# A change to a kernel

A Trainium2 kernel in raw Bass. Each change is traced through the code before it is run; then its result is given, and at the end why.

## The inputs

From the reference program:

~~~python
kernel_name = 'mk_perceiver_d2_seqx_r4_be4b20'
~~~

The reference program's inputs, by name, type and shape:

~~~text
x: float32 [1, 256, 512]
ctx_512: float32 [1, 4096, 128]
L0_xattn_Wq: float32 [512, 512]
L0_xattn_Wkv_expand: float32 [1024, 128]
L0_xattn_Wout: float32 [512, 512]
L0_attn_Wq: float32 [512, 512]
L0_attn_bq: float32 [512]
L0_attn_Wk: float32 [128, 512]
L0_attn_bk: float32 [128]
L0_attn_Wv: float32 [128, 512]
L0_attn_bv: float32 [128]
L0_attn_Wo: float32 [512, 512]
L0_attn_bo: float32 [512]
L0_attn_qn_w: float32 [32]
L0_attn_kn_w: float32 [32]
L0_attn_scale: float32 []
L0_ffn_router_w: float32 [32, 512]
L0_ffn_w_gate: float32 [32, 512, 192]
L0_ffn_w_up: float32 [32, 512, 192]
L0_ffn_w_down: float32 [32, 192, 512]
L1_xattn_Wq: float32 [2048, 512]
L1_xattn_w_kc_q: float32 [16, 128, 384]
L1_xattn_w_kc_kv: float32 [16, 128, 128]
L1_xattn_W_qr: float32 [16, 384, 64]
L1_xattn_W_kr: float32 [16, 128, 64]
L1_xattn_Wo: float32 [512, 2048]
L1_attn_W_in: float32 [512, 2320]
L1_attn_conv_w: float32 [4, 1280]
L1_attn_conv_b: float32 [1280]
L1_attn_dt_bias: float32 [16]
L1_attn_A_log: float32 [16]
L1_attn_D: float32 [16]
L1_attn_norm_scale: float32 [1024]
L1_attn_W_out: float32 [1024, 512]
L1_ffn_w_gate_up: float32 [2816, 512]
L1_ffn_w_down: float32 [512, 1408]
~~~

## The kernel

This version passes the check below. Parts that the changes do not touch are left out, as marked.

~~~python
from contextlib import ExitStack
import concourse.bass as bass
from concourse import mybir
P = 128
D = 512
KT = D // P
T = 256
NT = T // P
CD = 128
L = 4096
NH, HD = 16, 32
KVH = 4
HALF = HD // 2
WINDOW = 64
CAUSAL = 3 * P
KEYS = (slice(0, P), slice(P, 3 * P))
QKV = (NH + 2 * KVH) * HD
LN_EPS, RMS_EPS = 1e-5, 1e-8
NEG = -1e30
NE, TOPK, FI = 32, 8, 192
XH, XK, XQ, XR = 16, 128, 384, 64
QT = XQ // P
LEFT = P // 2
CH = 512
NCH = L // CH
DI, DS, SH, HP, CONV = 1024, 128, 16, 64, 4
XBC = DI + 2 * DS
CT = XBC // P
IT = DI // P
DIN = DI + XBC + SH
FF = 1408
GT, DT, FT = 2 * FF // P, D // P, FF // P
FC = FF // 4
FR = FC // (2 * FF // P)
QMAX, QEPS = 127.0, 1e-8
ROUND = 1.5 * 2 ** 23
RB1, RB2 = 2 * FF // XH, D // XH
BLOCKS = KT * GT + FT * DT
BG = 8
STORES = 16 * (KT + DT + 2)
PAIRS = NE // 2
# ... lines 42 to 44 left out
ALU = mybir.AluOpType
ACT = mybir.ActivationFunctionType
AX = mybir.AxisListType
class Chain:
    def __init__(self, engine, sem):
        self.engine, self.sem, self.n, self.base = engine, sem, 0, 0
    def __call__(self, instruction):
        instruction.then_inc(self.sem, 1)
        self.n += 1
        self.engine.wait_ge(self.sem, self.base + self.n)
class Marks:
    def __init__(self, sem, **counts):
        self.sem, self.before, n = sem, {}, 0
        for name, count in counts.items():
            self.before[name] = n
            n += count
    def at(self, name, k):
        return self.before[name] + k
def perceiver(nc, a, out):
    ctx = ExitStack()
    with ctx:
        def sb(name, shape, dt=F32, at=ctx):
            return at.enter_context(nc.sbuf_tensor(name, shape, dt))
        def sem(name):
            return ctx.enter_context(nc.semaphore(name))
        PS = ctx.enter_context(nc.psum_tensor("PS", [P, 8, 512], F32))
# ... lines 71 to 80 left out
        early = ExitStack()
        kvr = sb("kvr", [P, L // P, CD], F32, early)
        xH = sb("xH", [P, KT, T], F32R, early)
        xL = sb("xL", [P, KT, T], F32R, early)
# ... lines 85 to 89 left out
        CC = 8
        arena = ExitStack()
        A = lambda n, s, d=F32: sb(n, s, d, arena)
# ... lines 93 to 98 left out
        sm = A("sm", [P, 2, 4, CAUSAL]); pr = A("pr", [P, 2, 4, CAUSAL])
        nmx = A("nmx", [P, 2, NT, 4]); sums = A("sums", [P, NT, NH]); rec = A("rec", [P, NT, NH])
        PT = A("PT", [P, 4, 3, P])
# ... lines 102 to 121 left out
        w_rows = nc.dram_tensor("w_rows", [NE, T], F32)
        arena.close()
        arena = ExitStack()
        kvH, kvL = (A(n, [P, L // P, CD], F32R) for n in ("kvH", "kvL"))
        kvTH, kvTL = (A(n, [P, L], F32R) for n in ("kvTH", "kvTL"))
        qp = A("qp", [P, XH, T])
# ... lines 128 to 143 left out
        blocks = nc.dram_tensor("blocks", [P, BLOCKS, P], BF16)
        s_rows = nc.dram_tensor("s_rows", [2 * FF + D], F32)
# ... lines 146 to 160 left out
        after = A("after", [P, P]); upto = A("upto", [P, T]); gm = A("gm", [P, 3 * P])
# ... lines 162 to 180 left out
        q_ps = sem("q_ps"); q_ready = sem("q_ready")
        s_ps = sem("s_ps"); s_masked = sem("s_masked"); max_ready = sem("max_ready"); p_ready = sem("p_ready")
        pT_ps = sem("pT_ps"); pT_even = sem("pT_even"); pT_odd = sem("pT_odd"); o_ps = sem("o_ps")
        on_ready = sem("on_ready"); oT_ps = sem("oT_ps"); oT_ready = sem("oT_ready"); proj_ps = sem("proj_ps")
# ... lines 185 to 192 left out
        wT_ps = sem("wT_ps"); wT_ready = sem("wT_ready"); w_stored = sem("w_stored")
        kvT_ps = sem("kvT_ps"); kvTH_ready = sem("kvTH_ready"); kvTL_ready = sem("kvTL_ready"); kvH_ready = sem("kvH_ready"); kvL_ready = sem("kvL_ready")
        qtab_in = sem("qtab_in")
        wqX_in, kcq_in, wr2_in, wo2_in = ([sem(f"{n}{b}") for b in range(2)] for n in ("wqX_in", "kcq_in", "wr2_in", "wo2_in"))
# ... lines 197 to 221 left out
        def wait(eng, s, value):
            if not (isinstance(value, int) and value <= 0):
                eng.wait_ge(s, value)
        def pairs(eng, step, first=1):
            for i in range(first):
                for b in range(2):
                    step(2 * i + b, i, b)
            with eng.Fori(first, PAIRS // 2 - 1) as i:
                for b in range(2):
                    step(i * 2 + b, i, b)
            for b in range(2):
                step(PAIRS - 2 + b, PAIRS // 2 - 1, b)
        block = ctx.enter_context(nc.Block())
        def ctx_chunk(sp, c):
            rows = slice(c * CC * P, (c + 1) * CC * P)
            sp.dma_start(craw[:, c % 2], a["ctx"][rows].rearrange("(t p) d -> p t d", p=P)).then_inc(ctx_in[c % 2], 16)
            sp.dma_start(ccos[:, c % 2], a["cosK"][rows].rearrange("(t p) d -> p t d", p=P)).then_inc(ctx_in[c % 2], 16)
            sp.dma_start(csin[:, c % 2], a["sinK"][rows].rearrange("(t p) d -> p t d", p=P)).then_inc(ctx_in[c % 2], 16)
        @block.sync
        def _(sp):
# ... lines 242 to 260 left out
            def expert_weights(n, i, b):
                wait(sp, d_ready, n - 1)
                wait(sp, wL_ready, 2 * n - 2)
                sp.dma_start(rawG[:, b], a["wg"][n]).then_inc(raw_in[b], 16)
                sp.dma_start(rawU[:, b], a["wu"][n]).then_inc(raw_in[b], 16)
                sp.dma_start(rawD[:, b], a["wd"][n]).then_inc(raw_in[b], 16)
# ... lines 267 to 272 left out
            def token_weights(n, i, b):
                wait(sp, hw_ready, n - 1)
                for m in range(2):
                    sp.dma_start(wb[:, b, m], w_rows[2 * n + m].partition_broadcast(P)).then_inc(wb_in[b], 16)
                    sp.dma_start(wb[64 * m:64 * m + 64, b, 2], w_rows[2 * n + m].partition_broadcast(64)).then_inc(wb_in[b], 16)
# ... lines 278 to 291 left out
            def load_wq(n, i, b):
                sp.dma_start(wqX[:, b], a["wqX"][n].rearrange("p (k n) -> p k n", k=KT)).then_inc(wqX_in[b], 16)
            def load_kcq(n, i, b):
                sp.dma_start(kcq[:, b], a["kcq"][n]).then_inc(kcq_in[b], 16)
            def load_rank(n, i, b):
                sp.dma_start(wqr[:, b], a["wqr"][n].rearrange("p (k n) -> p k n", k=QT)).then_inc(wr2_in[b], 16)
                sp.dma_start(wkr[:, b], a["wkr"][n]).then_inc(wr2_in[b], 16)
# ... lines 299 to 305 left out
            def head_loads(n, i, b):
                if not (isinstance(n, int) and n + 2 >= XH):
                    sp.wait_ge(p1_done, n + 1)
                    load_wq(n + 2, i + 1, b)
                if not (isinstance(n, int) and (n + 1 >= XH or n == 0)):
                    sp.wait_ge(p2_done, n)
                    load_kcq(n + 1, i + b, 1 - b)
                if not (isinstance(n, int) and n < 2):
                    sp.wait_ge(p4_done, n - 2)
                    load_rank(n - 1, i + b - 1, 1 - b)
# ... lines 316 to 318 left out
            def load_out(n, b):
                sp.dma_start(kcv[:, b], a["kcv"][n]).then_inc(wo2_in[b], 16)
                sp.dma_start(woX[:, b], a["woX"][n]).then_inc(wo2_in[b], 16)
            sp.wait_ge(qp_ready, XH)
            def load_rows(n):
                sp.dma_start(wrow1[:], a["w1"].rearrange("(n p j) d -> n p j d", n=XH, j=2)[n]).then_inc(wrow_in, 16)
                for t in range(DT):
                    sp.dma_start(wrow2[t * (RB2 // DT):(t + 1) * (RB2 // DT)], a["w2"].rearrange("(n r t) d -> n t r d", n=XH, t=DT)[n][t]).then_inc(wrow_in, 16)
            def rows1(n, k):
                return blocks[:, k * GT:(k + 1) * GT].rearrange("(n r) t d -> n r (t d)", n=XH)[n]
            def rows2(n, t):
                return blocks[:, KT * GT:].rearrange("(n r) (m t) d -> n t r m d", n=XH, t=DT)[n][t]
            scales1 = s_rows[0:2 * FF].rearrange("(n p j) -> n p j", n=XH, j=2)
            scales2 = s_rows[2 * FF:].rearrange("(n p j) -> n p j", n=XH, j=1)
            def store_rows(n):
                for k in range(KT):
                    sp.dma_start(rows1(n, k), wint1[:, :, k * P:(k + 1) * P]).then_inc(wint_stored, 16)
                for t in range(DT):
                    sp.dma_start(rows2(n, t), wint2[t * (RB2 // DT):(t + 1) * (RB2 // DT)].rearrange("p (m d) -> p m d", d=P)).then_inc(wint_stored, 16)
                sp.dma_start(scales1[n], wscale[:, 0:2]).then_inc(wint_stored, 16)
                sp.dma_start(scales2[n], wscale[0:RB2, 2:3]).then_inc(wint_stored, 16)
            for b in range(2):
                load_out(b, b)
            load_rows(0)
            sp.wait_ge(kvL_ready, 1)
            sp.dma_start(win[:], a["win"].rearrange("(k p) n -> p k n", p=P)).then_inc(win_in, 16)
            def out_loads(n, i, b):
                last = isinstance(n, int) and n + 1 >= XH
                sp.wait_ge(wint_ready, n + 1)
                if not last:
                    load_rows(n + 1)
                store_rows(n)
                if not (isinstance(n, int) and (n == 0 or last)):
                    sp.wait_ge(oX_ps, n * NT)
                    load_out(n + 1, 1 - b)
# ... lines 354 to 373 left out
        def _(pool):
# ... lines 375 to 380 left out
            def rstd(k):
                pool.wait_ge(ln_var, k + 1)
                pool.tensor_tensor(ln_rs[:], ln_ve[:], mhalf[:], ALU.pow).then_inc(ln_rstd, 1)
# ... lines 384 to 388 left out
            for q in range(NT):
                ins = pool.affine_select(out=maskB[:, KEYS[q]], in_=maskA[:, KEYS[q]], compare_op=ALU.is_ge, fill=NEG, base=WINDOW - q * P,
                                         pattern=[[1, (q + 1) * P]], channel_multiplier=-1)
            ins.then_inc(consts_ready, 1)
            for c in range(L // P // CC):
                b = c % 2
                pool.wait_ge(ctx_in[b], 48 * (c // 2 + 1))
                dst = kvr[:, c * CC:(c + 1) * CC, :]
                def pair(t):
                    return t.rearrange("p t (i two) -> p t i two", two=2)
                def tab(t, lo, hi):
                    return t[:, :, lo:hi].unsqueeze(3).broadcast_to([P, CC, hi - lo, 2])
                pool.tensor_tensor(pair(crot[:, :, 0:64]), pair(craw[:, b, :, 64:128]), tab(csin[:, b], 0, 32), ALU.mult).then_inc(pool_step, 1)
                pool.tensor_tensor(pair(crot[:, :, 64:128]), pair(craw[:, b, :, 0:64]), tab(csin[:, b], 32, 64), ALU.mult).then_inc(pool_step, 1)
                step.n += 2
                step(pool.tensor_tensor(pair(dst), pair(craw[:, b]), tab(ccos[:, b], 0, 64), ALU.mult))
                ins = pool.tensor_tensor(dst, dst, crot[:], ALU.add)
                step(ins)
                pool.sem_inc(ctx_used, 1)
                if c == 1:
                    rstd(1)
            rstd(2)
            def split_down(n, i, b):
                pool.wait_ge(dH_ready, n + 1)
                pool.tensor_tensor(dL[:, b].rearrange("p m n -> p (m n)"), rawD[:, b], dH[:, b].rearrange("p m n -> p (m n)").bitcast(F32),
                                   ALU.subtract).then_inc(d_ready, 1)
            def pool_pair(n, i, b):
                pool.wait_ge(hu_ready, n + 1)
                pool.wait_ge(wb_in[b], (i + 1) * 64)
                wait(pool, hL_ready, n)
                pool.tensor_tensor(hw[:], hu[:], wb[:, b], ALU.mult).then_inc(hw_ready, 1)
                if not (isinstance(n, int) and n == PAIRS - 1):
                    split_down(n + 1, i + b, 1 - b)
            split_down(0, 0, 0)
            pairs(pool, pool_pair)
            rstd(3)
            def round_rows(n, i, b):
                pool.wait_ge(winv_ready, n + 1)
                pool.tensor_tensor(wrow1[:], wrow1[:], winv[:, 0:2].unsqueeze(2).broadcast_to([RB1 // 2, 2, D]), ALU.mult).then_inc(wdiv_ready, 1)
                pool.tensor_scalar(wrow2[:], wrow2[:], winv[0:RB2, 2:3], ROUND, ALU.mult, ALU.add)
                pool.wait_ge(wdiv_ready, n + 1)
                pool.tensor_tensor(wrow1[:], wrow1[:], rounding[0:RB1 // 2].unsqueeze(2).broadcast_to([RB1 // 2, 2, D]), ALU.add).then_inc(wrnd_ready, 1)
                pool.wait_ge(wrnd_ready, n + 1)
                wait(pool, wint_stored, n * STORES)
                pool.tensor_tensor(wint1[:], wrow1[:], rounding[0:RB1 // 2].unsqueeze(2).broadcast_to([RB1 // 2, 2, D]), ALU.subtract)
                pool.tensor_tensor(wint2[:], wrow2[:], rounding[0:RB2, 0:1].broadcast_to([RB2, FF]), ALU.subtract).then_inc(wint_ready, 1)
            step(pool.memset(rounding[:], ROUND))
            pairs(pool, round_rows)
            rstd(4)
            step(pool.memset(after[:], 1.0))
            pool.affine_select(out=after[:], in_=after[:], compare_op=ALU.is_gt, fill=0.0, base=0, pattern=[[-1, P]],
                               channel_multiplier=1).then_inc(ssm_consts, 1)
            step(pool.memset(upto[:], 1.0))
            pool.affine_select(out=upto[:], in_=upto[:], compare_op=ALU.is_ge, fill=0.0, base=0, pattern=[[1, T]],
                               channel_multiplier=-1).then_inc(ssm_consts, 1)
            pool.tensor_copy(identb[:], ident[:]).then_inc(identb_ready, 1)
            step(pool.memset(ones[:], 1.0))
            step(pool.memset(xp[:, :, 0:CONV - 1], 0.0))
            pool.sem_inc(ssm_consts, 1)
            pool.wait_ge(ssm_dve.sem, ssm_dve.at("a", 1))
            pool.wait_ge(ssm_consts, 3)
            avh = av[:].transpose([0, 2, 1])
            def pool_ssm(n, i, b):
                wait(pool, d_ps, n - 1)
                pool.tensor_tensor(ua[:, b, 0:2], after[:].unsqueeze(1).broadcast_to([P, 2, P]),
                                   avh[:, n].unsqueeze(2).broadcast_to([P, NT, P]), ALU.mult)
                pool.tensor_tensor(ua[:, b, 2], ones[:], avh[:, n, 1:2].broadcast_to([P, P]), ALU.mult).then_inc(ua_ready, 1)
# ... lines 456 to 465 left out
                pool.wait_ge(late_act.sem, late_act.at("sgF", n + 1))
                pool.tensor_tensor(hF[:, n // 4, (n % 4) * FC:(n % 4 + 1) * FC].rearrange("p (r t) -> p t r", t=GT),
                                   sgF[:, n % 2].rearrange("p (t r) -> p t r", t=GT), us[:, n % 2].rearrange("p (t r) -> p t r", t=GT),
                                   ALU.mult).then_inc(hF_ready, 1)
        @block.scalar
        def _(act):
            act.wait_ge(kvA_ps, 1)
            act.activation(kTA[:], PS[:, 0:2, :].rearrange("p b (h t) -> p (b h) t", t=T), ACT.Copy).then_inc(kvA_ready, 1)
            act.activation(vA[:], PS[:, 2:4, :], ACT.Copy).then_inc(kvA_ready, 1)
            for k in range(2):
                act.wait_ge(xnT_ps, k + 1)
                act.activation(xnT[:], PS[:, 0:2, :].rearrange("p b (h t) -> p (b h) t", t=T), ACT.Copy).then_inc(xnT_ready, 1)
                if k == 0:
                    act.wait_ge(q_ps, 1)
                    act.activation(qTA[:], PS[:, 4:6, :].rearrange("p b (h t) -> p (b h) t", t=T), ACT.Copy).then_inc(q_ready, 1)
                else:
                    for q in range(NT):
                        act.wait_ge(msq, q + 1)
                        act.activation(ms[:, q], ms[:, q], ACT.Sqrt).then_inc(rms_ready, 1)
                    act.wait_ge(qkT_ps, 1)
                    act.activation(qkT[:, 0:4, :], PS[:, 4:6, :].rearrange("p b (h t) -> p (b h) t", t=T), ACT.Copy).then_inc(qkT_ready, 1)
                    act.activation(qkT[:, 4, :], PS[:, 6, 0:T], ACT.Copy).then_inc(qkT_ready, 1)
                def exps(t):
                    act.wait_ge(max_ready, 4 * k + t + 1)
                    for j in range(4):
                        for q in range(NT):
                            ins = act.activation(pr[:, t % 2, j, KEYS[q]], sm[:, t % 2, j, KEYS[q]], ACT.Exp,
                                                 bias=nmx[:, t % 2, q, j:j + 1], accum_out=sums[:, q, 4 * t + j:4 * t + j + 1])
                    ins.then_inc(p_ready, 1)
                exps(0)
                for t in range(4):
                    for j in (1, 3):
                        act.wait_ge(pT_ps, 16 * k + 4 * t + j + 1)
                        act.activation(PT[:, j], PS[:, 5, 0:3 * P].rearrange("p (b t) -> p b t", t=P), ACT.Copy).then_inc(pT_odd, 1)
                    if t < 3:
                        exps(t + 1)
                act.wait_ge(oT_ps, k + 1)
                act.activation(oT[:], PS[:, 0:2, :].rearrange("p b (h t) -> p (b h) t", t=T), ACT.Copy).then_inc(oT_ready, 1)
            act.wait_ge(xnT_ps, 3)
            src = PS[:, 0:2, :].rearrange("p b (h t) -> p (b h) t", t=T)
            act.activation(xnT[:], src, ACT.Copy).then_inc(xnT_ready, 1)
            act.wait_ge(xnT_ready, 3)
            act.activation(xH[:], xnT[:], ACT.Copy).then_inc(xH_ready, 1)
            def split_gate_up(n, i, b):
                act.wait_ge(raw_in[b], (i + 1) * 48)
                wait(act, gu_done, n - 1)
                act.activation(gH[:, b].rearrange("p k m n -> p (k m n)"), rawG[:, b], ACT.Copy).then_inc(wH_ready, 1)
                act.activation(uH[:, b].rearrange("p k m n -> p (k m n)"), rawU[:, b], ACT.Copy).then_inc(wH_ready, 1)
                wait(act, down_done, n - 1)
                act.activation(dH[:, b].rearrange("p m n -> p (m n)"), rawD[:, b], ACT.Copy).then_inc(dH_ready, 1)
            def act_pair(n, i, b):
                if not (isinstance(n, int) and n == PAIRS - 1):
                    split_gate_up(n + 1, i + b, 1 - b)
                if isinstance(n, int) and n == 0:
                    act.wait_ge(wT_ps, 1)
                    act.activation(wT[:], PS[0:NE, 7, 0:T], ACT.Copy).then_inc(wT_ready, 1)
                act.wait_ge(gu_done, n + 1)
                wait(act, hu_ready, n)
                act.activation(sg[:], PS[:, 3 * b:3 * b + 3, 0:T], ACT.Silu).then_inc(sg_ready, 1)
                act.wait_ge(hw_ready, n + 1)
                wait(act, down_done, n - 1)
                act.activation(hH[:, b], hw[:], ACT.Copy).then_inc(hH_ready, 1)
            split_gate_up(0, 0, 0)
            act.wait_ge(lmax_ready, 1)
            for t in range(NT):
                ins = act.activation(ex[:, t], PS[:, 6, t * NE:(t + 1) * NE], ACT.Exp, bias=lmx[:, t:t + 1])
            ins.then_inc(ex_ready, 1)
            pairs(act, act_pair)
            act.wait_ge(x_done, 3)
            act.activation(kvH[:], kvr[:], ACT.Copy).then_inc(kvH_ready, 1)
            for c in range(NCH):
                act.wait_ge(kvT_ps, c + 1)
                act.activation(kvTH[:, c * CH:(c + 1) * CH], PS[:, c % 4, :], ACT.Copy).then_inc(kvTH_ready, 1)
            act.wait_ge(xnT_ps, 4)
            act.activation(xnT[:], PS[:, 4:6, :].rearrange("p b (h t) -> p (b h) t", t=T), ACT.Copy).then_inc(xnT_ready, 1)
            def act_head(n, i, b):
                if not (isinstance(n, int) and n + 1 >= XH):
                    act.wait_ge(p1_done, n + 2)
                    wait(act, p2_done, n)
                    act.activation(qh[:, 1 - b], PS[:, 1 - b, 0:T], ACT.Copy).then_inc(qh_ready, 1)
                if not (isinstance(n, int) and n < 2):
                    low_rank(n - 2)
            def low_rank(n):
                act.wait_ge(p3_done, n + 1)
                wait(act, p4_done, n)
                act.activation(qr[:], PS[0:XR, 6, 0:T], ACT.Copy).then_inc(qr_ready, 1)
                act.wait_ge(p4_done, n + 1)
                act.activation(qp[:, n], PS[:, 7, 0:T], ACT.Copy).then_inc(qp_ready, 1)
            act.wait_ge(p1_done, 1)
            act.activation(qh[:, 0], PS[:, 0, 0:T], ACT.Copy).then_inc(qh_ready, 1)
            pairs(act, act_head, 2)
            low_rank(XH - 2)
            low_rank(XH - 1)
            def stage_query(n, b):
                act.activation(qsH[:, b], qp[:, n], ACT.Copy).then_inc(qsH_ready, 1)
            def exps_of(n, b, c):
                for q in range(NT):
                    if c == 0:
                        act.wait_ge(nm_ready, n * NT + (q + 1))
                    at = sp_[:, q, c * CH:(c + 1) * CH]
                    act.activation(at, at, ACT.Exp, bias=nmX[:, b, q:q + 1], accum_out=csum[:, b, q, c:c + 1]).then_inc(exp_done, 1)
            def context_out(n, b):
                act.wait_ge(v_done, n * NCH + NCH)
                act.activation(cT[:, b], PS[:, 6, 0:T], ACT.Copy).then_inc(cT_ready, 1)
            def values_out(n, b):
                act.wait_ge(vX_ps, n + 1)
                act.activation(vT[:, b], PS[:, 7, 0:T], ACT.Copy).then_inc(vX_ready, 1)
# ... lines 573 to 617 left out
            def act_ssm(n, i, b):
                act.wait_ge(d_ps, n + 1)
                wait(act, mh_ready, n - 1)
                act.activation(decay[:, b], PS[:, 6 + b, 0:3 * P], ACT.Exp).then_inc(decay_ready, 1)
# ... lines 622 to 626 left out
            for t in range(NT):
                act.wait_ge(late_dve.sem, late_dve.at("y", t + 1))
                ins = act.activation(xdt[:, t], y[:, t], ACT.Square, accum_out=ss[:, t:t + 1])
            ins.then_inc(late_act.sem, 1)
            for m in range(IT):
                act.wait_ge(late_pe.sem, late_pe.at("yT", m // 4 + 1))
# ... lines 633 to 638 left out
            def integers(t):
                act.wait_ge(hr_ready, t + 1)
                act.activation(hq[:, t], hr[:, t], ACT.Copy, bias=-ROUND).then_inc(hq_ready, 1)
# ... lines 642 to 645 left out
                act.activation(sgF[:, n % 2], gs[:, n % 2], ACT.Silu, scale=sx[:, n // 4:n // 4 + 1]).then_inc(late_act.sem, 1)
                if n == 6:
                    integers(0)
            for t in range(NT):
                if t:
                    integers(t)
                act.wait_ge(late_pe.sem, late_pe.at("hqT", t + 1))
                act.activation(hqT[:, :, t * P:(t + 1) * P], PSb[:, 6 - 2 * t:8 - 2 * t, :].rearrange("p b n -> p (b n)")[:, 0:FF].rearrange("p (k t) -> p k t", t=P),
                               ACT.Copy).then_inc(hqT_ready, 1)
        @block.vector
        def _(dve):
            step = Chain(dve, dve_step)
            def layer_norm(k, stats=True):
                if stats:
                    for t in range(NT):
                        ins = dve.bn_stats(ln_st[:, t, :], x[:, t, :])
                    step(ins)
                for t in range(NT):
                    ins = dve.bn_aggr(ln_mv[:, t, :], ln_st[:, t, :])
                step(ins)
                step(dve.tensor_scalar(ln_ve[:], ln_mv[:, :, 1], LN_EPS, None, ALU.add))
                dve.sem_inc(ln_var, 1)
                dve.wait_ge(ln_rstd, k + 1)
                for t in range(NT):
                    dve.tensor_scalar(xn[:, t, :], x[:, t, :], ln_mv[:, t, 0:1], ln_rs[:, t:t + 1],
                                      ALU.subtract, ALU.mult).then_inc(xn_ready, 1)
            def attention(k, scale, mask, head_major):
                def masked(t):
                    for h in range(2):
                        two = slice(2 * h, 2 * h + 2)
                        dve.wait_ge(s_ps, 8 * k + 2 * t + h + 1)
                        ins = dve.scalar_tensor_tensor(sm[:, t % 2, two], PS[:, two, 0:CAUSAL], scale,
                                                       mask[:].unsqueeze(1).broadcast_to([P, 2, CAUSAL]), ALU.mult, ALU.add)
                        ins.then_inc(s_masked, 1)
                    dve.wait_ge(s_masked, 8 * k + 2 * t + 2)
                    for q in range(NT):
                        ins = dve.tensor_reduce(nmx[:, t % 2, q], sm[:, t % 2, :, KEYS[q]], AX.X, ALU.max, negate=True)
                    ins.then_inc(max_ready, 1)
                masked(0)
                masked(1)
                for t in range(4):
                    for j in (0, 2):
                        dve.wait_ge(pT_ps, 16 * k + 4 * t + j + 1)
                        dve.tensor_copy(PT[:, j], PS[:, 4, 0:3 * P].rearrange("p (b t) -> p b t", t=P)).then_inc(pT_even, 1)
                    if t + 2 < 4:
                        masked(t + 2)
                dve.wait_ge(o_ps, k + 1)
                step(dve.reciprocal(rec[:], sums[:]))
                for q in range(NT):
                    r = rec[:, q, :].rearrange("p (t j) -> p t j", t=4)
                    if not head_major:
                        r = r.transpose([0, 2, 1])
                    dve.tensor_tensor(on[:, q, :].rearrange("p (g h d) -> p g h d", g=4, d=HD),
                                      PS[:, 6 + q, :].rearrange("p (g h d) -> p g h d", g=4, d=HD),
                                      r.unsqueeze(3).broadcast_to([P, 4, 4, HD]), ALU.mult).then_inc(on_ready, 1)
                for q in range(NT):
                    dve.wait_ge(proj_ps, NT * k + q + 1)
                    step(dve.tensor_tensor(x[:, q, :], x[:, q, :], PS[:, 2 + q, :], ALU.add))
                    if q == NT - 1:
                        dve.sem_inc(x_done, 1)
                    ins = dve.bn_stats(ln_st[:, q, :], x[:, q, :])
                    ins.then_inc(dve_step, 1)
                    step.n += 1
                dve.wait_ge(dve_step, step.n)
# ... lines 710 to 717 left out
            NQK = NH + KVH
            for q in range(NT):
# ... lines 720 to 739 left out
                step(dve.tensor_tensor(r[3], odd, c, ALU.mult))
                dve.tensor_tensor(deven, r[0], r[1], ALU.subtract).then_inc(dve_step, 1)
                step.n += 1
                step(dve.tensor_tensor(dodd, r[2], r[3], ALU.add))
# ... lines 744 to 746 left out
            dve.wait_ge(xH_ready, 1)
            step(dve.tensor_tensor(xL[:], xnT[:], xH[:].bitcast(F32), ALU.subtract))
            dve.sem_inc(xL_ready, 1)
            def split_gate_up(n, i, b):
                for j, (raw, hi, lo) in enumerate(((rawG, gH, gL), (rawU, uH, uL))):
                    dve.wait_ge(wH_ready, n * 2 + (j + 1))
                    dve.tensor_tensor(lo[:, b].rearrange("p k m n -> p (k m n)"), raw[:, b],
                                      hi[:, b].rearrange("p k m n -> p (k m n)").bitcast(F32), ALU.subtract).then_inc(wL_ready, 1)
            def dve_pair(n, i, b):
                if not (isinstance(n, int) and n == PAIRS - 1):
                    split_gate_up(n + 1, i + b, 1 - b)
                dve.wait_ge(sg_ready, n + 1)
                wait(dve, hw_ready, n)
                dve.tensor_tensor(hu[:], sg[:], PS[:, 3 * b:3 * b + 3, T:2 * T], ALU.mult).then_inc(hu_ready, 1)
                dve.wait_ge(hH_ready, n + 1)
                dve.tensor_tensor(hL[:, b], hw[:], hH[:, b].bitcast(F32), ALU.subtract).then_inc(hL_ready, 1)
            split_gate_up(0, 0, 0)
            dve.wait_ge(logit_ps, 1)
            logits = PS[:, 6, 0:NT * NE].rearrange("p (t e) -> p t e", e=NE)
            step(dve.tensor_reduce(lmx[:], logits, AX.X, ALU.max))
            step(dve.tensor_scalar(lmx[:], lmx[:], -1.0, None, ALU.mult))
            dve.sem_inc(lmax_ready, 1)
            dve.wait_ge(ex_ready, 1)
            for t in range(NT):
                step(dve.max(top[:, t], ex[:, t]))
                step(dve.match_replace(rest[:, t], top[:, t], ex[:, t], 0.0))
            step(dve.tensor_tensor(rest[:], ex[:], rest[:], ALU.subtract))
            step(dve.tensor_reduce(wsum[:], rest[:], AX.X, ALU.add))
            step(dve.reciprocal(wsum[:], wsum[:]))
            step(dve.tensor_tensor(wt[:], rest[:], wsum[:].unsqueeze(2).broadcast_to([P, NT, NE]), ALU.mult))
            dve.sem_inc(wt_ready, 1)
            pairs(dve, dve_pair)
            dve.wait_ge(down_done, PAIRS)
            for t in range(NT):
                step(dve.tensor_tensor(x[:, t, :], x[:, t, :], PS[:, 6 + t, :], ALU.add))
            dve.sem_inc(x_done, 1)
            layer_norm(3)
            for c in range(NCH):
                dve.wait_ge(kvTH_ready, c + 1)
                dve.tensor_tensor(kvTL[:, c * CH:(c + 1) * CH], PS[:, c % 4, :], kvTH[:, c * CH:(c + 1) * CH].bitcast(F32),
                                  ALU.subtract).then_inc(kvTL_ready, 1)
            dve.wait_ge(kvH_ready, 1)
            dve.tensor_tensor(kvL[:], kvr[:], kvH[:].bitcast(F32), ALU.subtract).then_inc(kvL_ready, 1)
            dve.wait_ge(qtab_in, 32)
            def dve_head(n, i, b):
                dve.wait_ge(p2_done, n + 1)
                wait(dve, qb_ready, n)
                big = PS[:, 2 + 2 * b:4 + 2 * b, :].rearrange("p k (h t) -> p (k h) t", t=T)
                dve.tensor_tensor(qm1[:], big[:, 0:QT], cosQ[:], ALU.mult)
                dve.tensor_tensor(qm2[:, 0], big[:, 1], sinQ[:, 0], ALU.mult)
                dve.tensor_tensor(qm2[:, 1], big[:, 0], sinQ[:, 1], ALU.mult)
                dve.tensor_tensor(qm2[0:LEFT, 2], big[LEFT:P, 2], sinQ[LEFT:P, 2], ALU.mult)
                dve.tensor_tensor(qm2[LEFT:P, 2], big[0:LEFT, 2], sinQ[0:LEFT, 2], ALU.mult).then_inc(qm_ready, 1)
                dve.wait_ge(qm_ready, n + 1)
                wait(dve, p3_done, n - 1)
                dve.tensor_tensor(qb[:, b], qm1[:], qm2[:], ALU.add).then_inc(qb_ready, 1)
            pairs(dve, dve_head, 2)
            def stage_query(n, b):
                dve.wait_ge(qsH_ready, n + 1)
                dve.tensor_tensor(qsL[:, b], qp[:, n], qsH[:, b].bitcast(F32), ALU.subtract).then_inc(qsL_ready, 1)
            def scores_out(n, c, b):
                for q in range(NT):
                    dve.wait_ge(sX_ps, n * (NT * NCH) + (NT * c + q + 1))
                    dve.tensor_scalar(sp_[:, q, c * CH:(c + 1) * CH], PS[:, q, :], 1.0, None, ALU.mult, ALU.max,
                                      accum_out=cmax[:, q, c:c + 1]).then_inc(sX_out, 1)
                    if c == NCH - 1:
                        dve.wait_ge(sX_out, n * (NT * NCH) + (NT * c + q + 1))
                        dve.tensor_reduce(nmX[:, b, q:q + 1], cmax[:, q], AX.X, ALU.max, negate=True).then_inc(nm_ready, 1)
            def add_out(n, b, q):
                dve.wait_ge(oX_ps, n * NT + (q + 1))
                dve.wait_ge(rec_ready, n + 1)
                wait(dve, oX_added, n * NT + q)
                dve.scalar_tensor_tensor(x[:, q, :], PS[:, 7, :], recX[:, b, q:q + 1], x[:, q, :], ALU.mult, ALU.add).then_inc(oX_added, 1)
            def dve_scores(n, i, b):
                last = isinstance(n, int) and n + 1 >= XH
                for c in range(NCH):
# ... lines 823 to 825 left out
                    dve.tensor_tensor(pL[:, c % 2], PS[:, 2 + 2 * (c % 2):4 + 2 * (c % 2), :].rearrange("p k (h t) -> p (k h) t", t=T),
                                      pH[:, c % 2].bitcast(F32), ALU.subtract).then_inc(pL_ready, 1)
                    if c == 6 and not (isinstance(n, int) and n == 0):
                        add_out(n - 1, 1 - b, 0)
# ... lines 830 to 862 left out
            def row_scales(scale, inverse, src):
                step(dve.tensor_reduce(scale, src, AX.X, ALU.max, apply_absolute_value=True))
                step(dve.tensor_scalar(scale, scale, 1.0 / QMAX, QEPS, ALU.mult, ALU.max))
                step(dve.reciprocal(inverse, scale))
            def turned_weights(n, b):
                dve.wait_ge(wqT_ps, n + 1)
                dve.tensor_copy(wturned[:, 0:SH * BG * P].rearrange("p (n d) -> p n d", n=SH)[:, n], PSb[:, 4 + b, :]).then_inc(wqT_ready, 1)
# ... lines 870 to 888 left out
            for m in range(0, CT, 2):
                for k in range(1, CONV):
                    for c in (m, m + 1):
                        if k == 1:
                            dve.wait_ge(ssm_act.sem, ssm_act.at("tap", c + 1))
                        ins = dve.scalar_tensor_tensor(cv[:, c], xp[:, c, k:k + T], cw[:, c, k:k + 1], cv[:, c], ALU.mult, ALU.add)
                        if c == m:
                            ins.then_inc(dve_step, 1)
                            step.n += 1
                    step(ins)
                dve.sem_inc(ssm_dve.sem, 2)
            dve.wait_ge(ssm_pe.sem, ssm_pe.at("g", 1))
# ... lines 901 to 907 left out
            def dve_ssm(n, i, b):
                dve.wait_ge(decay_ready, n + 1)
                wait(dve, y_ps, n - 1)
                dve.tensor_tensor(mh[:, b], decay[:, b], gm[:], ALU.mult).then_inc(mh_ready, 1)
                if not (isinstance(n, int) and n < 3):
                    turned_weights(n - 3, 1 - b)
# ... lines 914 to 934 left out
            def rounded(t):
                dve.wait_ge(hF_ready, 4 * (t + 1))
                row_scales(hs[:, t:t + 1], hsi[:, t:t + 1], hF[:, t])
                dve.tensor_scalar(hr[:, t], hF[:, t], hsi[:, t:t + 1], ROUND, ALU.mult, ALU.add).then_inc(hr_ready, 1)
            def scale1(c):
                return swb[:, c * FC:(c + 1) * FC].rearrange("p (r t) -> p t r", t=GT)
# ... lines 941 to 960 left out
        def _(pe):
            def transpose_tiles(src, bank, done):
                for kt in range(KT):
                    for t in range(NT):
                        at = (kt % 2) * T + t * P
                        mm = pe.transpose(PS[:, bank + kt // 2, at:at + P], src[:, t, kt * P:(kt + 1) * P], ident[:])
                mm.then_inc(done, 1)
            def attention(k, q, kk, v, col, wo, wo_in):
                def scores(t):
                    for j in range(4):
                        if t and j % 2 == 0:
                            pe.wait_ge(s_masked, 8 * k + 2 * t + j // 2 - 1)
                        for i in range(NT):
                            mm = pe.matmul(PS[:, j, KEYS[i]], q(t, j)[:, i * P:(i + 1) * P], kk(t, j)[:, 0:(i + 1) * P], start=True, stop=True)
                        if j % 2:
                            mm.then_inc(s_ps, 1)
                def values(t, j):
                    if j % 2 == 0:
                        pe.wait_ge(pT_even, 8 * k + 2 * t + j // 2 + 1)
                    else:
                        pe.wait_ge(pT_odd, 8 * k + 2 * t + j // 2 + 1)
                    c = col(t, j)
                    pe.matmul(PS[:, 6, c:c + HD], PT[:, j, 0], v(t, j, 0), start=True, stop=True)
                    pe.matmul(PS[:, 7, c:c + HD], PT[:, j, 1], v(t, j, 0), start=True, stop=False)
                    mm = pe.matmul(PS[:, 7, c:c + HD], PT[:, j, 2], v(t, j, 1), start=False, stop=True)
                    if t == 3 and j == 3:
                        mm.then_inc(o_ps, 1)
                scores(0)
                scores(1)
                for t in range(4):
                    if t + 2 < 4:
                        scores(t + 2)
                    pe.wait_ge(p_ready, 4 * k + t + 1)
                    for j in range(4):
                        if j >= 2 or t > 0:
                            prev = 8 * k + 2 * t + j // 2
                            pe.wait_ge(pT_odd if j % 2 else pT_even, prev)
                        for b in range(3):
                            mm = pe.transpose(PS[:, 4 + j % 2, b * P:(b + 1) * P], pr[:, t % 2, j, b * P:(b + 1) * P], ident[:])
                        mm.then_inc(pT_ps, 1)
                        if j:
                            values(t, j - 1)
                    values(t, 3)
                for q_ in range(NT):
                    pe.wait_ge(on_ready, NT * k + q_ + 1)
                transpose_tiles(on, 0, oT_ps)
                pe.wait_ge(oT_ready, k + 1)
                pe.wait_ge(wo_in, 16)
                for i in range(NT):
                    for kt in range(KT):
                        mm = pe.matmul(PS[:, 2 + i, :], oT[:, kt, i * P:(i + 1) * P], wo[:, kt, :], start=(kt == 0), stop=(kt == KT - 1))
                    mm.then_inc(proj_ps, 1)
            pe.wait_ge(ctxT_in, 16)
            pe.wait_ge(wkvA_in, 16)
            for m in range(KT):
                pe.matmul(PS[:, m // 2, (m % 2) * T:(m % 2 + 1) * T], wkvA[:, m * P:(m + 1) * P], ctxT[:], start=True, stop=True)
            for i in range(NT):
                mm = pe.matmul(PS[:, 2 + i, :], ctxT[:, i * P:(i + 1) * P], wkvA[:, D:2 * D], start=True, stop=True)
            mm.then_inc(kvA_ps, 1)
            pe.wait_ge(consts_ready, 2)
            pe.wait_ge(xn_ready, NT)
            pe.wait_ge(kvA_ready, 1)
            transpose_tiles(xn, 0, xnT_ps)
# ... lines 1024 to 1062 left out
            def gate_up(n, i, b):
                pe.wait_ge(wL_ready, n * 2 + 2)
                wait(pe, hu_ready, n - 1)
                for m in range(3):
                    for j, (hi, lo) in enumerate(((gH, gL), (uH, uL))):
                        for kt in range(KT):
                            for c, (w, v) in enumerate(((hi, xH), (hi, xL), (lo, xH))):
                                mm = pe.matmul(PS[:, 3 * b + m, j * T:(j + 1) * T], w[:, b, kt, m, :], v[:, kt, :],
                                               start=(kt == 0 and c == 0), stop=(kt == KT - 1 and c == 2))
                mm.then_inc(gu_done, 1)
            def down(n, i, b):
                first, last = (isinstance(n, int) and n == e for e in (0, PAIRS - 1))
                pe.wait_ge(hL_ready, n + 1)
                pe.wait_ge(d_ready, n + 1)
                for t in range(NT):
                    for m in range(3):
                        for c, (h, w) in enumerate(((hH, dH), (hH, dL), (hL, dH))):
                            mm = pe.matmul(PS[:, 6 + t, :], h[:, b, m, t * P:(t + 1) * P], w[:, b, m, :],
                                           start=(first and m == 0 and c == 0), stop=(last and m == 2 and c == 2),
                                           skip_group_check=True)
                mm.then_inc(down_done, 1)
            def pe_pair(n, i, b):
                if not (isinstance(n, int) and n == PAIRS - 1):
                    gate_up(n + 1, i + b, 1 - b)
                down(n, i, b)
# ... lines 1088 to 1094 left out
            for c in range(NCH):
                if c >= 4:
                    pe.wait_ge(kvTL_ready, c - 3)
                for j in range(4):
                    mm = pe.transpose(PS[:, c % 4, j * P:(j + 1) * P], kvr[:, 4 * c + j, :], ident[:])
                mm.then_inc(kvT_ps, 1)
            pe.wait_ge(xn_ready, 4 * NT)
# ... lines 1102 to 1104 left out
            def p1(n, i, b):
                pe.wait_ge(wqX_in[b], (i + 1) * 16)
                wait(pe, qh_ready, n - 1)
                for kt in range(KT):
                    mm = pe.matmul(PS[:, b, 0:T], wqX[:, b, kt, :], xnT[:, kt, :], start=(kt == 0), stop=(kt == KT - 1))
                mm.then_inc(p1_done, 1)
            def p2(n, i, b):
                pe.wait_ge(kcq_in[b], (i + 1) * 16)
                pe.wait_ge(qh_ready, n + 1)
                wait(pe, qm_ready, n - 1)
                for m in range(QT):
                    mm = pe.matmul(PS[:, 2 + 2 * b + m // 2, (m % 2) * T:(m % 2 + 1) * T], kcq[:, b, m * P:(m + 1) * P], qh[:, b, :],
                                   start=True, stop=True)
                mm.then_inc(p2_done, 1)
            def p3(n, i, b):
                pe.wait_ge(wr2_in[b], (i + 1) * 32)
                pe.wait_ge(qb_ready, n + 1)
                wait(pe, qr_ready, n)
                for m in range(QT):
                    mm = pe.matmul(PS[0:XR, 6, 0:T], wqr[:, b, m, :], qb[:, b, m, :], start=(m == 0), stop=(m == QT - 1))
                mm.then_inc(p3_done, 1)
            def p4(n, i, b):
                pe.wait_ge(qr_ready, n + 1)
                wait(pe, qp_ready, n)
                pe.matmul(PS[:, 7, 0:T], wkr[:, b, :], qr[:], start=True, stop=True).then_inc(p4_done, 1)
            def pe_head(n, i, b):
                late = not (isinstance(n, int) and n < 2)
                if not (isinstance(n, int) and n + 1 >= XH):
                    p1(n + 1, i + b, 1 - b)
                if late:
                    p3(n - 2, i - 1, b)
                p2(n, i, b)
                if late:
                    p4(n - 2, i - 1, b)
# ... lines 1139 to 1143 left out
            def scores(n, b, c):
                if c == 0:
                    pe.wait_ge(qsL_ready, n + 1)
                for q in range(NT):
                    wait(pe, sX_out, n * (NT * NCH) + (NT * c + q - 1))
                    for j, (w, v) in enumerate(((qsH, kvTH), (qsH, kvTL), (qsL, kvTH))):
                        mm = pe.matmul(PS[:, q, :], w[:, b, q * P:(q + 1) * P], v[:, c * CH:(c + 1) * CH], start=(j == 0), stop=(j == 2))
                    mm.then_inc(sX_ps, 1)
            def turn(n, c):
                wait(pe, pL_ready, n * NCH + (c - 1))
                for q in range(NT):
                    pe.wait_ge(exp_done, n * (NT * NCH) + (NT * c + q + 1))
                    for j in range(4):
                        at = (j % 2) * T + q * P
                        mm = pe.transpose(PS[:, 2 + 2 * (c % 2) + j // 2, at:at + P], sp_[:, q, (4 * c + j) * P:(4 * c + j + 1) * P], ident[:])
                mm.then_inc(t_done, 1)
            def weigh(n, c):
                pe.wait_ge(pL_ready, n * NCH + (c + 1))
                if c == 0:
                    wait(pe, cT_ready, n)
                for j in range(4):
                    for k, (w, v) in enumerate(((kvH, pH), (kvH, pL), (kvL, pH))):
                        mm = pe.matmul(PS[:, 6, 0:T], w[:, 4 * c + j, :], v[:, c % 2, j, :],
                                       start=(c == 0 and j == 0 and k == 0), stop=(c == NCH - 1 and j == 3 and k == 2))
                mm.then_inc(v_done, 1)
            def values(n, b, loads):
                pe.wait_ge(wo2_in[b], loads * 32)
                pe.wait_ge(cT_ready, n + 1)
                wait(pe, oX_added, n * NT)
                pe.matmul(PS[:, 7, 0:T], kcv[:, b, :], cT[:, b, :], start=True, stop=True).then_inc(vX_ps, 1)
            def head_out(n, b, q):
                if q:
                    pe.wait_ge(oX_added, n * NT + 1)
                else:
                    pe.wait_ge(vX_ready, n + 1)
                pe.matmul(PS[:, 7, :], vT[:, b, q * P:(q + 1) * P], woX[:, b, :], start=True, stop=True).then_inc(oX_ps, 1)
            def pe_scores(n, i, b):
# ... lines 1181 to 1195 left out
                weigh(n, NCH - 1)
            pe.wait_ge(kvL_ready, 1)
            for c in range(NCH):
                scores(0, 0, c)
# ... lines 1200 to 1238 left out
            Y = PS[:, 0:4, :].rearrange("p (l b) (h c) -> p l (b h) c", l=NT, c=HP)
            xdth = xdt[:].rearrange("p t (h c) -> p t h c", c=HP)
            def log_decay(n, i, b):
                pe.wait_ge(ua_ready, n + 1)
                wait(pe, decay_ready, n - 1)
                pe.matmul(PS[:, 6 + b, 0:T], ua[:, b, 0, :], upto[:], start=True, stop=False)
                pe.matmul(PS[:, 6 + b, P:T], ua[:, b, 2, :], upto[:, 0:P], start=False, stop=True)
                pe.matmul(PS[:, 6 + b, T:T + P], ua[:, b, 1, :], upto[:, 0:P], start=True, stop=True).then_inc(d_ps, 1)
            def ssm_out(n, i, b):
                pe.wait_ge(mh_ready, n + 1)
                pe.matmul(Y[:, 0, n, :], mh[:, b, 0:P], xdth[:, 0, n, :], start=True, stop=True)
                pe.matmul(Y[:, 1, n, :], mh[:, b, P:T], xdth[:, 0, n, :], start=True, stop=False)
                pe.matmul(Y[:, 1, n, :], mh[:, b, T:], xdth[:, 1, n, :], start=False, stop=True).then_inc(y_ps, 1)
            def pe_ssm(n, i, b):
                if not (isinstance(n, int) and n == SH - 1):
                    log_decay(n + 1, i + b, 1 - b)
                ssm_out(n, i, b)
                if isinstance(n, int) and n == 2:
                    pe.wait_ge(wblk_in, 64)
                if not (isinstance(n, int) and n < 2):
                    turn_blocks(n - 2, groups[:, n - 2], b, BG)
            groups = wblk[:, 0:SH * BG].rearrange("p (n e) d -> p n e d", n=SH)
            def turn_blocks(n, src, b, count, ready=None):
                wait(pe, wqT_ready, n - 1 if ready is None else ready)
                for m in range(count):
                    mm = pe.transpose(PSb[:, 4 + b, m * P:(m + 1) * P], src[:, m, :], identb[:])
                mm.then_inc(wqT_ps, 1)
# ... lines 1266 to 1302 left out
            def turn_inner(t):
                pe.wait_ge(hq_ready, t + 1)
                for m in range(FT):
                    mm = pe.transpose(PSb[:, 6 - 2 * t + m // 8, (m % 8) * P:(m % 8 + 1) * P], hq[:, t, m * P:(m + 1) * P], identb[:])
                mm.then_inc(late_pe.sem, 1)
            def down_inner(t):
                pe.wait_ge(hqT_ready, t + 1)
                for m in range(FT):
                    mm = pe.matmul(PS[:, t, :], hqT[:, m, t * P:(t + 1) * P], w2T[:, m, :], start=(m == 0), stop=(m == FT - 1))
                mm.then_inc(inner_done, 1)
# ... lines 1313 to 1317 left out
def rope_table(length, dim):
    import numpy as np
    e = np.arange(0, dim, 2, dtype=np.float32) / np.float32(dim)
    inv = (np.float32(1) / (10000.0 ** e.astype(np.float64)).astype(np.float32)).astype(np.float32)
    f = (np.arange(length, dtype=np.float32)[:, None] * inv[None, :]).astype(np.float64)
    return np.cos(f).astype(np.float32), np.sin(f).astype(np.float32)
# ... lines 1324 to 1337 left out
    def up(w):
        w = w.reshape(PAIRS, 2, KT, P, FI).transpose(0, 3, 2, 1, 4)
        left = w[..., P:].reshape(PAIRS, P, KT, 1, P)
        return c(np.concatenate([w[..., :P], left], axis=3).reshape(PAIRS, P, KT * 3 * P))
    def down(w):
        w = w.reshape(PAIRS, 2, FI, D)
        left = w[:, :, P:].reshape(PAIRS, 1, P, D)
        return c(np.concatenate([w[:, :, :P], left], axis=1).transpose(0, 2, 1, 3).reshape(PAIRS, P, 3 * D))
# ... lines 1346 to 1363 left out
def kernel(**inputs):
# ... lines 1365 to 1370 left out
    for name, v in layouts({k: np.asarray(v) for k, v in inputs.items()}).items():
        arrays[f"in_{name}"] = v
        aps[name] = nc.dram_tensor(f"in_{name}", v.shape, mb.dt.from_np(v.dtype), kind="ExternalInput").ap()
    out = nc.dram_tensor("out_0", (1, T, D), F32, kind="ExternalOutput").ap()
# ... lines 1375 to 1378 left out
~~~

## The check

Each version is built for the chip and then run in the instruction-level simulator with its race detector on. The run must end, and the outputs must be finite and agree with the reference within bounds. A version can fail by a data race, a semaphore race, a deadlock, NaN or inf, wrong values, a read of memory that it has not written, or a refusal by the build. The simulator fills memory that was never written with NaN and refuses most reads of bytes that still belong to an earlier tile. The race detector takes semaphore waits and drains, with what follows from them, as order. Queue order serves between TensorE's matmuls and transposes, except in the row-tile case below; on another engine it does not order a compute instruction's write after an earlier compute instruction's read, whatever the distance. It also counts as data races, when nothing orders them, two engines on one PSUM bank and 32-partition quadrant, reads included; two matmuls from different row tiles of one tiling mode into one bank and quadrant; and two Pool instructions in which different Q7 cores both read or both write the same 16 partitions, the cores being counted from each operand's start partition. A wait on an engine's compute instruction covers its earlier compute instructions. Most reads of SBUF or PSUM bytes last written under another tensor's name are refused, padding included.

## Change 1, to the kernel above

~~~diff
--- before.py
+++ after.py
@@ -422,6 +422,8 @@
             split_down(0, 0, 0)
             pairs(pool, pool_pair)
             rstd(3)
+            pool.wait_ge(kvH_ready, 1)
+            pool.tensor_tensor(kvL[:], kvr[:], kvH[:].bitcast(F32), ALU.subtract).then_inc(kvL_ready, 1)
             def round_rows(n, i, b):
                 pool.wait_ge(winv_ready, n + 1)
                 pool.tensor_tensor(wrow1[:], wrow1[:], winv[:, 0:2].unsqueeze(2).broadcast_to([RB1 // 2, 2, D]), ALU.mult).then_inc(wdiv_ready, 1)
@@ -491,7 +493,7 @@
                         for q in range(NT):
                             ins = act.activation(pr[:, t % 2, j, KEYS[q]], sm[:, t % 2, j, KEYS[q]], ACT.Exp,
                                                  bias=nmx[:, t % 2, q, j:j + 1], accum_out=sums[:, q, 4 * t + j:4 * t + j + 1])
-                    ins.then_inc(p_ready, 1)
+                        ins.then_inc(p_ready, 1)
                 exps(0)
                 for t in range(4):
                     for j in (1, 3):
@@ -532,12 +534,12 @@
             ins.then_inc(ex_ready, 1)
             pairs(act, act_pair)
             act.wait_ge(x_done, 3)
-            act.activation(kvH[:], kvr[:], ACT.Copy).then_inc(kvH_ready, 1)
             for c in range(NCH):
                 act.wait_ge(kvT_ps, c + 1)
                 act.activation(kvTH[:, c * CH:(c + 1) * CH], PS[:, c % 4, :], ACT.Copy).then_inc(kvTH_ready, 1)
             act.wait_ge(xnT_ps, 4)
             act.activation(xnT[:], PS[:, 4:6, :].rearrange("p b (h t) -> p (b h) t", t=T), ACT.Copy).then_inc(xnT_ready, 1)
+            act.activation(kvH[:], kvr[:], ACT.Copy).then_inc(kvH_ready, 1)
             def act_head(n, i, b):
                 if not (isinstance(n, int) and n + 1 >= XH):
                     act.wait_ge(p1_done, n + 2)
@@ -671,6 +673,8 @@
                                       ALU.subtract, ALU.mult).then_inc(xn_ready, 1)
             def attention(k, scale, mask, head_major):
                 def masked(t):
+                    if t >= 2:
+                        dve.wait_ge(p_ready, 16 * k + 4 * (t - 1))
                     for h in range(2):
                         two = slice(2 * h, 2 * h + 2)
                         dve.wait_ge(s_ps, 8 * k + 2 * t + h + 1)
@@ -785,8 +789,6 @@
                 dve.wait_ge(kvTH_ready, c + 1)
                 dve.tensor_tensor(kvTL[:, c * CH:(c + 1) * CH], PS[:, c % 4, :], kvTH[:, c * CH:(c + 1) * CH].bitcast(F32),
                                   ALU.subtract).then_inc(kvTL_ready, 1)
-            dve.wait_ge(kvH_ready, 1)
-            dve.tensor_tensor(kvL[:], kvr[:], kvH[:].bitcast(F32), ALU.subtract).then_inc(kvL_ready, 1)
             dve.wait_ge(qtab_in, 32)
             def dve_head(n, i, b):
                 dve.wait_ge(p2_done, n + 1)
@@ -990,8 +992,8 @@
                 for t in range(4):
                     if t + 2 < 4:
                         scores(t + 2)
-                    pe.wait_ge(p_ready, 4 * k + t + 1)
                     for j in range(4):
+                        pe.wait_ge(p_ready, 16 * k + 4 * t + j + 1)
                         if j >= 2 or t > 0:
                             prev = 8 * k + 2 * t + j // 2
                             pe.wait_ge(pT_odd if j % 2 else pT_even, prev)
~~~

### Trace

1. The hunks in order.
   - Pool gains a wait on `kvH_ready` and the subtract that writes `kvL`, after `rstd(3)`.
   - ACT's `exps` increments `p_ready` once per `j`, so 4 per `t` and 16 per `k`.
   - ACT's `kvH` copy moves below the eight `kvTH` copies and the fourth `xnT` copy.
   - DVE's `masked(t)` waits for `p_ready` at `16 * k + 4 * (t - 1)` when t >= 2.
   - DVE loses the `kvH_ready` wait and the `kvL` subtract.
   - PE's `p_ready` wait moves inside `for j`, at `16 * k + 4 * t + j + 1`.

2. `p_ready` counts. k=0, t=0 gives 1..4 and t=3 gives 13..16; k=1, t=0 gives 17..20 and the last value is 32. PE asks for 1 at (0,0,0), 11 at (0,2,2) and 32 at (1,3,3). Each value is reached by the increment behind the second `q` of that `j`, which covers both `KEYS` slices, columns 0..383. The transposes read only `pr[:, t % 2, j, ...]`, so the finer count is exact. ACT alone increments.

3. Does `sm` get overwritten while `exps` still reads it? The old cover was `pT_ps` at j=2, behind a `p_ready` for all four heads. Now `pT_ps` 3 proves only heads 0..2 of t=0, and `masked(2)` writes `sm[:, 0]`, head 3 included. The new wait asks for 4 at t=2, which is the end of `exps(0)`, and 8 at t=3, the end of `exps(1)`. For k=1 these are 20 and 24. `nmx[:, t % 2]` is written after the same wait. This closes.

4. Across k, `masked(0)` of k=1 overwrites slots read by `exps(2)` and `exps(3)`. DVE has passed `dve.wait_ge(o_ps, k + 1)`, whose increment follows PE's wait for 16. `sums` is read by the reciprocal behind the same wait.

5. `pr` reuse: `exps(t+1)` follows ACT's wait for `pT_ps` 16k+4t+4, so all transposes of t-1 are done. Banks 4 and 5 at k=1: the first transpose waits for 17, which covers ACT's earlier `qkT` copies out of banks 4..6. Those from t=0, j=2 on keep the `pT_even`/`pT_odd` waits.

6. Is there a cycle? `masked(2)` needs `exps(0)`, which needs `max_ready` 1 from `masked(0)`. `masked(3)` needs `exps(1)`, which follows ACT's odd copies at t=0 (`pT_ps` 2 and 4). PE gives those after `scores(2)`, which needs `s_masked` 3 and 4 from `masked(1)`. `scores(3)` needs 5 and 6 from `masked(2)`. Nothing circles.

7. The `kvH` move. ACT now needs `kvT_ps` 1..8 and `xnT_ps` 4 first. The latter needs `xn_ready` 8, hence `ln_rstd` 4 from Pool's `rstd(3)`, which stands before Pool's new wait. DVE's `kvTL` loop needs only `kvTH_ready`. No deadlock.

8. Legality and data: Pool reads `kvr` and `kvH` and writes `kvL`, all SBUF, [128,32,128], 4-byte, starting at partition 0. The form matches `split_down`, an F32R result from a bitcast F32 operand. The Trainium skill's GPSIMD page warns that one Pool instruction is no barrier for the next, but each core keeps its own 16 partitions here. `kvH` arrives behind `kvH_ready` 1, and `kvr` was finished in the context loop.

9. Old bytes under `kvH` and `kvL`, from the closed arena: ACT passed `x_done` 3, after `down_done` PAIRS, and that covers PE, the `hw`/`hL` reads and Pool's `split_down`. Pool inherits it through `kvH_ready`.

10. Consumers: PE has `pe.wait_ge(kvL_ready, 1)` before `scores(0, 0, c)` and all `weigh` calls; that also implies `kvH`. The count remains one increment from one engine.

11. Who overwrites `kvr` after `early` closes? Formerly `qb_ready` 1 implied the DVE read was over, and hence so did `qp_ready` 16. That implication is gone, so `load_out` and `load_rows(0)` are no longer ordered after the subtract. SP does wait for `kvL_ready` before the `win` load, a placement that fits `win` being the tensor over `kvr`. Score-phase writes that follow from PE's scores are ordered by step 10. The closing of `early`, the addresses and the waits before `p1(0)` are left out, so no overlap or missing bank wait can be shown.

12. Pool's `round_rows` starts after the subtract; it needs `winv_ready`, from work after `load_rows(0)`, and SP has passed `kvL_ready` by `out_loads`. No circle.

13. Weighing: no printed line yields a fault. The riskiest new access is Pool's late read of `kvr` against the `win` load, closed by `sp.wait_ge(kvL_ready, 1)`; next is `sm` reuse, closed by the new DVE wait. The residual doubt is the hidden layout over `kvr`. The forecast is a pass.

Verdict before the run: it passes the check (chance of passing: 83 in 100).

### Result

The version passed the check.

## Why change 1 passed

A near version failed with a data race:

~~~text
RaceCondition: Single-core race (core 0)
WRITE(sm) without proper synchronization with prior op READ(sm) which is Activation instruction #11, but this WRITE is only synchronized with Activation instructions through #10.
Prior Instruction I-891 : ACT Activation out=[dt.float32@pr_set+1152:[[3072, 128], [1, 128]], dt.float32@sums_set+3:[[32, 128], [1, 1]]] in=[dt.float32@sm_set+1152:[[3072, 128], [1, 128]], dt.float32@nmx_set+3:[[16, 128], [1, 1]], 1, 0] func=ActivationFunctionType.Exp 
[cut]
~~~

From that version to this one:

~~~diff
--- before.py
+++ after.py
@@ -674,4 +674,6 @@
             def attention(k, scale, mask, head_major):
                 def masked(t):
+                    if t >= 2:
+                        dve.wait_ge(p_ready, 16 * k + 4 * (t - 1))
                     for h in range(2):
                         two = slice(2 * h, 2 * h + 2)
~~~

The place most likely to break is the reuse of `sm[:, t % 2]`. With `p_ready` now raised once per head, `pT_ps` 3 proves only that PE waited for `p_ready` 3, so heads 0 to 2 of t=0 are done. `masked(2)` then rewrites all four heads of slot 0.

The near version lacked the DVE wait, and its message names exactly that gap. The pending read is at `sm_set+1152`, which is 3 × 384, so head 3 of slot 0. Its `sums_set+3` and 128 columns make it t=0, j=3, q=0. Counting ACT's activations (four copies, then two per head) makes it #11, while `p_ready` 3 covers through #10.

`dve.wait_ge(p_ready, 16 * k + 4 * (t - 1))` asks for 4 and 8 at k=0, and 20 and 24 at k=1. Those are the ends of `exps(0)` and `exps(1)`, so both `sm` and `nmx` are free. In the original kernel one `p_ready` increment after all four heads, which PE awaited before any transpose, gave the same protection through `pT_ps`.

The deciding rule, from the check's text and the message, is that a write needs a wait covering the last earlier read on another engine. `kvL` on Pool stays ordered by `kvH_ready` before it and `kvL_ready` after it.

The trace in hindsight. The forecast was right, and step 3 decided it: it found that `pT_ps` 3 proves only heads 0 to 2, and that the waits for 4 and 8 (20 and 24 at k=1) close the gap. The near version's message confirms the gap. The recounted values 11, 32, `s_masked` 3 to 6 and `xn_ready` 8 hold.

One detail of step 4 is false: `masked(0)` of k=1 writes only slot 0, last read by `exps(2)`, and it is `masked(1)` that overwrites slot 1, last read by `exps(3)`. Its conclusion holds, since both calls come after DVE's `o_ps` wait. 

Step 11 left the bytes over `kvr` open and inferred that `win` lies there. Step 12's source of `winv_ready` is also in left-out lines. The pass settles both doubts for the simulator's check: no unordered overlap and no deadlock was met. It settles nothing about the chip.

To carry over. When a semaphore is raised per head instead of per group, check each buffer whose reuse relied on the group count through another engine's later semaphore. Recount which reads that later semaphore still proves finished.
